# A change to a kernel

A Trainium2 kernel in raw Bass. Each change is traced through the code before it is run; then its result is given, and at the end why.

## The inputs

From the reference program:

~~~python
kernel_name = 'mk_flamingo_gated_d4_seqx_r4_8a89f1'
~~~

The reference program's inputs, by name, type and shape:

~~~text
x: float32 [8, 256, 256]
ctx_768: float32 [8, 256, 192]
mask_BxS_bk0: bool [8, 256]
g_xattn: float32 [4]
g_ffn: float32 [4]
L0_xattn_Wv: float32 [128, 256]
L0_xattn_bv: float32 [128]
L0_xattn_Wt: float32 [128, 192]
L0_xattn_bt: float32 [128]
L0_ffn_router_w: float32 [8, 256]
L0_ffn_router_b: float32 [8]
L0_ffn_w1: float32 [8, 256, 1024]
L0_ffn_b1: float32 [8, 1024]
L0_ffn_w2: float32 [8, 1024, 256]
L0_ffn_b2: float32 [8, 256]
L0_ffn_gamma: float32 [256]
L0_ffn_beta: float32 [256]
L1_xattn_Wq: float32 [256, 256]
L1_xattn_Wkv: float32 [512, 192]
L1_ffn_Wg: float32 [8, 256]
L1_ffn_W1: float32 [8, 682, 256]
L1_ffn_W2: float32 [8, 682, 256]
L1_ffn_W3: float32 [8, 256, 682]
L2_xattn_w_q: float32 [256, 1024]
L2_xattn_w_k: float32 [192, 1024]
L2_xattn_w_v: float32 [192, 1024]
L2_xattn_w_o: float32 [1024, 256]
L2_xattn_b_o: float32 [256]
L2_ffn_gate_w: float32 [8, 256]
L2_ffn_gate_bias: float32 [8]
L2_ffn_w1: float32 [8, 256, 256]
L2_ffn_w3: float32 [8, 256, 256]
L2_ffn_w2: float32 [8, 256, 256]
L2_ffn_sw1: float32 [512, 256]
L2_ffn_sw3: float32 [512, 256]
L2_ffn_sw2: float32 [256, 512]
L3_xattn_Wq: float32 [256, 256]
L3_xattn_bq: float32 [256]
L3_xattn_Wk: float32 [192, 256]
L3_xattn_bk: float32 [256]
L3_xattn_Wv: float32 [192, 256]
L3_xattn_bv: float32 [256]
L3_xattn_Wo: float32 [256, 256]
L3_xattn_bo: float32 [256]
L3_ffn_g_info: float32 [12, 2, 256]
L3_ffn_W_qkv: float32 [256, 768]
L3_ffn_W_proj: float32 [256, 256]
L3_ffn_b_proj: float32 [256]
~~~

## The kernel

This version passes the check below. Parts that the changes do not touch are left out, as marked.

~~~python
import math
from collections import defaultdict
from contextlib import ExitStack
import concourse.bass as bass
from concourse import mybir
F32 = mybir.dt.float32
U8 = mybir.dt.uint8
I32 = mybir.dt.int32
F32R = mybir.dt.float32r
ALU = mybir.AluOpType
ACT = mybir.ActivationFunctionType
AXX = mybir.AxisListType.X
RMAX = bass.bass_isa.ReduceOp.max
P = 128
B, S, D = 8, 256, 256
T = S // P
NT = B * T
DC = D // P
CTX, CK = 192, 96
NH = 16
# ... lines 21 to 26 left out
BLOCKS = 8 * XROWS // 512 + 8
F1T = -(-F1 // P)
F2 = 256
NE = 8
# ... lines 31 to 38 left out
class Wide:
# ... lines 40 to 42 left out
        self.heads, self.pairs, self.last = NH * B, NH * B // 4, NH * B + 8
        self.rooms, self.place, self.used = (5, 6, 7), {}, [0, 0, 0]
# ... lines 45 to 50 left out
    def jobs(self, i):
        u, r = i // 4 + self.AHEAD, i % 4
        jobs = [("kvq"[r], u)] if r < 3 and 0 <= u < self.pairs else []
# ... lines 54 to 62 left out
        self.banks, self.rooms = ((0, 1), (5, 6, 7)) if self.proj else ((0, 1, 5), (6, 7))
        self.top, self.vs = (50 if own else 48), 17
        self.packs = 16 * (10 if own else 6)
        self.base = defaultdict(int)
# ... lines 67 to 79 left out
        self.total = {"ct": 16 * B, "cs": 2 * B, "xs": B, "ws": 6, "qs": B, "ks": B, "xh": B, "kh": B, "qh": B, "st": NH * B,
                      "s": NH * B, "e": NH * B, "cl": NH * B, "oc": 2 * B, "pv": 4 * B, "ones": 16 * 6,
                      "mx": NH * B, "nh": 2 * B, "um": B, "ux": B}
# ... lines 83 to 101 left out
L3X = Packed("l3x", 0.25, bias=True, clip=True)
# ... lines 103 to 105 left out
class Mix:
    def __init__(self, name, f, ring, parts, slots, shared):
        self.name, self.f, self.ring, self.parts, self.slots, self.shared = name, f, ring, parts, slots, shared
        self.ft = -(-f // P)
        self.first = NBLK if shared else 0
        self.jobs = [tuple(range(shared))] * self.first + [(shared + k,) for k in range(NE + DYN)]
        self.sets = shared + NE + DYN
        self.tiles = [[(w, h) for w in job for h in range(self.ft)] for job in self.jobs]
# ... lines 114 to 127 stand in the diff
        for q in range(ring):
            for part in range(parts):
                self.total[f"w{q + ring * part}"] = 16 * len(range(q, self.sets, ring))
    def loaded(self, w, part):
        q = f"w{w % self.ring + self.ring * part}"
        return q, self.base[q] + 16 * (w // self.ring + 1)
# ... lines 134 to 136 left out
L1F = Mix("l1f", F1, 2, 2, 8, 0)
L2F = Mix("l2f", F2, 5, 1, 5, 2)
# ... lines 139 to 152 left out
class Chain:
    def __init__(self, eng, sem, base=0):
        self.eng, self.sem, self.base, self.k, self.total = eng, sem, base, 0, base
    def loop(self, i, per):
        self.total = self.base = self.total + self.k
        self.base = self.total + i * per
# ... lines 159 to 162 left out
        self.base, self.k = self.total, 0
    def link(self, ins):
        self.k += 1
        ins.then_inc(self.sem, 1)
        self.eng.wait_ge(self.sem, self.base + self.k)
def build(nc, a, out, layers=8):
    ctx = ExitStack()
    with ctx:
        def sb(name, shape, dt=F32):
            return ctx.enter_context(nc.sbuf_tensor(name, shape, dt))
# ... lines 173 to 190 left out
        w13 = under("w13", [P, n13])
# ... lines 192 to 229 left out
        ew = under("ew", [P, 2, EW])
        ewl = sb("ewl", [P, 2, EW], F32R)
# ... lines 232 to 239 stand in the diff
        def weights(e, s, w, part=None):
            flat = e[:, :, :].rearrange("p u w -> p (u w)")
            o, size, up = w % s.ring * expert_size(s.f), expert_size(s.f), expert_size(s.f) - s.ft * D
            return flat[:, slice(o, o + size) if s.parts == 1 else slice(o, o + up) if part == 0 else slice(o + up, o + size)]
        def expert(s, w):
            f = s.f
            full, part = f // P * P, DC * P if f % P else 0
            n, cuts = DC * full, []
            for e in (ewh, ewl):
                o = w % s.ring * expert_size(f)
                e = e[:, :, :].rearrange("p u w -> p (u w)")[:, o:o + expert_size(f)]
                cuts.append((e[:, 0:n].rearrange("p (c f) -> p c f", c=DC),
                             e[:, n:2 * n].rearrange("p (c f) -> p c f", c=DC),
                             e[:, 2 * n:2 * n + part].rearrange("p (c f) -> p c f", c=DC) if part else None,
                             e[:, 2 * n + part:expert_size(f)].rearrange("p (c f) -> p c f", c=-(-f // P))))
# ... lines 255 to 260 stand in the diff
        ct = sb("ct", [CK, 2, S])
        bst = sb("bst", [P, T, 6]); mv = sb("mv", [P, T, 2]); rstd = sb("rstd", [P, T])
        qT = arena[:, 0:8 * S].rearrange("p (g s) -> p g s", g=8)
        kT = arena[:, 8 * S:16 * S].rearrange("p (g s) -> p g s", g=8)
        on = [sb(f"on{t}", [P, D]) for t in range(T)]
        xt2 = arena[:, ARENA - DC * S:ARENA].rearrange("p (c s) -> p c s", c=DC)
# ... lines 267 to 273 left out
        rooms = {}
        for s in (L1F, L2F):
# ... lines 276 to 282 left out
            if s.shared:
                halves = [arena[:, n + 2048 + k * 512:n + 2560 + k * 512] for k in range(4)]
                seconds, r.all = arena[:, n + 1024:n + 2048], arena[:, n:n + NT * D]
            else:
                halves = [arena[:, n + 1024:n + 1536]] + [w13[:, k * 512:k * 512 + 512] for k in range(3)]
                seconds, r.all = w13[:, 1536:2560], arena[:, 0:NT * D]
# ... lines 289 to 295 stand in the diff
            n = math.prod(shape)
            return [split[:, o + k * n:o + (k + 1) * n] for k in range(3)]
        both_ = ewl[:, :, :].rearrange("p u w -> p (u w)")
        wq2, wk2 = (both_[0:r, 4 * inner * k:4 * inner * (k + 1)].rearrange("p (w c f) -> p w c f", w=2, c=2)
                    for k, r in ((0, P), (1, CK)))
        wv2 = split[0:CK, 8192:8192 + 4 * inner].rearrange("p (w c f) -> p w c f", w=2, c=2)
# ... lines 302 to 315 left out
        idle = sb("idle", [P, 3])
        pidle = sb("pidle", [P, 1])
        norms = sb("norms", [P, 2 * T])
        diag = arena[:, 7680:7680 + T * P].rearrange("p (t q) -> p t q", t=T)
        mhalf = sb("mhalf", [P, 2 * NH]); minus1 = sb("minus1", [P, T])
        strict = sb("strict", [P, P])
# ... lines 322 to 328 stand in the diff
        dyni = sb("dyni", [P, 2, NE], I32)
        ebase = sb("ebase", [P, 4, NE])
        more = sb("more", [P, 4, NE])
        lg = sb("lg", [P, NT, NE]); sel = sb("sel", [P, NT, NE]); gm = sb("gm", [P, NT])
# ... lines 333 to 336 left out
        kinds = sb("kinds", [P, 2, T, B, 2])
        zeros = sb("zeros", [P, 1, S]); umax = sb("umax", [P, 1])
# ... lines 339 to 350 stand in the diff
                   "xh", "kh", "qh", "um", "ux", "dve")
# ... lines 352 to 358 stand in the diff
        sm = group("sim", "q", "sq", "qc", "prod", "sums", "sqrt", "dve", "pool")
        table = nc.dram_tensor("rows_by_expert", (BLOCKS, 512, D), F32, kind="Internal").ap()
        block = ctx.enter_context(nc.Block())
        n_phase = {"l0x": 1, "l0f": 2, "l1x": 3, "l1f": 4, "l2x": 5, "l2f": 6, "l3x": 7, "sim": 8, "l3f": 9}
        order = [["l0x"], ["l0f"], ["l1x"], ["l1f"], ["l2x"], ["l2f"], ["l3x"], ["sim", "l3f"]]
        run = [n for l in order[:layers] for n in l]
        asked, requests = {}, 0
# ... lines 366 to 377 left out
        def _(sp):
            sp.dma_start(x[:, :, :], a["x"].rearrange("b (t p) d -> p (b t) d", p=P)).then_inc(g["x_in"], 16)
            for dst, src in ((w0v[:, :, :], a["w0v"]), (w0t[:, :, :], a["w0t"]), (b0v[:, :], a["b0v"]),
                             (b0t[:, :], a["b0t"]), (gates_x[:, :], a["g_xattn"].partition_broadcast(P)),
                             (gates_f[:, :], a["g_ffn"].partition_broadcast(P))):
                sp.dma_start(dst, src).then_inc(g["w0_in"], 16)
            def contexts(name, sem_in, sem_used, per):
                if n_phase[name] > 1:
                    sp.wait_ge(g["phase"], n_phase[name] - 1)
                sp.dma_start(ct[:, :, :], a["ctxT"][0, :, :, :]).then_inc(sem_in, 16)
                with sp.Fori(1, B) as n:
                    sp.wait_ge(sem_used, n * per)
                    sp.dma_start(ct[:, :, :], a["ctxT"][n, :, :, :]).then_inc(sem_in, 16)
            contexts("l0x", l0x["ct"], l0x["vt"], 1)
            def load_set(s, w, src):
                n = w - s.shared
                if n < 0:
                    src = src[NE + w, :, :]
                elif n < NE:
                    src = src[n, :, :]
                else:
                    e = sp.value_load(dyni[0:1, 0, n - NE:n - NE + 1], min_val=0, max_val=NE - 1)
                    src = src[bass.ds(e, 1), :, :].rearrange("o p w -> (o p) w")
                up = expert_size(s.f) - s.ft * D
                for part in range(s.parts):
                    cols = slice(0, expert_size(s.f)) if s.parts == 1 else (slice(0, up), slice(up, expert_size(s.f)))[part]
                    sp.dma_start(weights(ew, s, w, part), src[:, cols]).then_inc(mo[s.loaded(w, part)[0]], 16)
            def first_experts(s, src):
                if not s.shared:
                    sp.wait_ge(g["phase"], n_phase[s.name] - 1)
                else:
                    b, k = L2X.place["q", L2X.pairs - 1]
                    sp.wait_ge(wx[f"mp{b}"], k + 1)
                for w in range(s.ring):
                    load_set(s, w, src)
            def experts(s, src):
# ... lines 414 to 419 left out
                def rows_for(k):
                    e = k - s.first
                    if e == 0:
                        sp.wait_ge(m["sc"], at["sc"] + 16 * 2 * NT)
# ... lines 424 to 521 left out
        def _(pool):
# ... lines 523 to 533 left out
            pool.wait_ge(g["consts"], 11)
            done = [11]
            def select(t, fill, base, pattern, cm, op=ALU.not_equal):
                pool.wait_ge(g["consts"], done[0])
                nc.gpsimd.affine_select(out=t, in_=t, compare_op=op, fill=fill, base=base,
                                        pattern=pattern, channel_multiplier=cm).then_inc(g["consts"], 1)
# ... lines 540 to 549 left out
            pool.wait_ge(g["consts"], done[0])
            nc.gpsimd.memset(strict[:, :], 1.0).then_inc(g["consts"], 1)
            done[0] += 1
            select(strict[:, :], 0.0, 0, [[1, P]], -1, ALU.is_gt)
            pool.wait_ge(g["consts"], done[0])
            nc.gpsimd.memset(within[:, :, :], 1.0).then_inc(g["consts"], 1)
            pool.wait_ge(g["consts"], done[0] + 1)
            nc.gpsimd.memset(within[:, :, 0:1], 0.0).then_inc(g["consts"], 1)
            done[0] += 2
            for e in range(NE):
                for row, value in enumerate((e * XROWS, e * (XROWS // 512) + 1, e, NE * XROWS // 512 + e)):
                    nc.gpsimd.memset(ebase[:, row, e:e + 1], float(value)).then_inc(g["consts"], 1)
                    done[0] += 1
            g["n_consts"] = done[0]
            pool.dma_start(w01, a["w01"]).then_inc(g["w0f_in"], 16)
            pool.dma_start(w02, a["w02"]).then_inc(g["w0f_in"], 16)
# ... lines 566 to 570 left out
            later = [(raw1[:, 0, :, :], a["wq_l3x"]), (raw1[0:CK, 1, :, :], a["wk_l3x"]), (raw1[0:CK, 2, :, :], a["wv_l3x"])]
            later2 = [(raw2[0], a["wq_l2x"]), (raw2[1], a["wk_l2x"]), (raw2[2], a["wv_l2x"]), (wo["l2x"], a["wo_l2x"])]
# ... lines 573 to 578 left out
            for dst, src in loads:
                pool.dma_start(dst, src).then_inc(g["att_in"], 16)
            g["n_loads"] = len(loads)
            def root(m, k, out_, in_, power):
                pool.wait_ge(g["rq"], m["asked"] + k)
                nc.gpsimd.tensor_tensor(out_, in_, power, ALU.pow).then_inc(g["rd"], 1)
            def split_packed(s):
# ... lines 586 to 588 left out
                for dst, r, w in cuts:
                    nc.gpsimd.tensor_copy(dst[0:r, 0, :, :], raw[0:r, w, :, :]).then_inc(m["ws"], 1)
                pool.wait_ge(m["ws"], at["ws"] + 3)
                for dst, r, w in cuts:
                    nc.gpsimd.tensor_tensor(dst[0:r, 1, :, :], raw[0:r, w, :, :], dst[0:r, 0, :, :], ALU.subtract)\
                        .then_inc(m["ws"], 1)
            def packing(s):
                m, at = pk, s.base
                pool.wait_ge(g["phase"], n_phase[s.name] - 1)
                def used(what, n):
# ... lines 599 to 604 stand in the diff
                        pool.wait_ge(m["ct"], at["ct"] + 16 * p + 16)
                        if p > 0:
                            used("v", p - 1)
                        nc.gpsimd.tensor_copy(cT16[:, 0, :, :], ct[:, :, :]).then_inc(m["cs"], 1)
                        pool.wait_ge(m["cs"], at["cs"] + 2 * p + 1)
                        nc.gpsimd.tensor_tensor(cT16[:, 1, :, :], ct[:, :, :], cT16[:, 0, :, :], ALU.subtract)\
# ... lines 611 to 616 stand in the diff
                    for part in range(s.parts):
                        q, n = s.loaded(w, part)
                        k = w * s.parts + part
                        whole, low, high = (weights(t, s, w, part) for t in (ew, ewl, ewh))
                        pool.wait_ge(m[q], n)
                        nc.gpsimd.tensor_copy(high, whole).then_inc(m["wh"], 1)
                        pool.wait_ge(m["wh"], at["wh"] + k + 1)
                        nc.gpsimd.tensor_tensor(low, whole, high, ALU.subtract).then_inc(m["ws"], 1)
                all_rows = table.rearrange("b s d -> (b s) d")
                pool.wait_ge(g["phase"], n_phase[s.name] - 1)
# ... lines 627 to 631 left out
                pool.wait_ge(m["sl"], at["sl"] + 1)
                for t in range(NT):
                    for w in range(2):
# ... lines 635 to 661 stand in the diff
                    if n > 0:
                        b, k = s.place["v", 4 * n - 1]
                        pool.wait_ge(m[f"mp{b}"], k + 1)
                    pool.wait_ge(m["ct"], 16 * n + 16)
                    nc.gpsimd.tensor_copy(cT2[:, 0, :, :], ct[:, :, :]).then_inc(m["cs"], 1)
                    pool.wait_ge(m["cs"], 2 * n + 1)
                    nc.gpsimd.tensor_tensor(cT2[:, 1, :, :], ct[:, :, :], cT2[:, 0, :, :], ALU.subtract)\
                        .then_inc(m["cs"], 1)
                def normalise(i):
                    total = esum[:, i % NH, :]
                    pool.wait_ge(m["e"], i + 1)
                    nc.gpsimd.tensor_tensor(total, total, minus1[:, 0:T], ALU.pow).then_inc(m["psum"], 1)
                    pool.wait_ge(m["psum"], i + 1)
# ... lines 675 to 686 stand in the diff
                        normalise(i)
            for name in run:
                if name == "l0x":
                    root(l0x, 1, rstda[:, :], rstda[:, :], mhalf[:, 0:NT])
                    with pool.Fori(0, B) as n:
                        root(l0x, n + 2, norms[:, :], norms[:, :], mhalf[:, 0:2 * T])
# ... lines 693 to 711 left out
        def _(dve):
            V = nc.vector
            stt, ts, tt = V.scalar_tensor_tensor, V.tensor_scalar, V.tensor_tensor
            def root(m, k, ins):
                ins.then_inc(g["rq"], 1)
                dve.wait_ge(g["rd"], m["asked"] + k)
# ... lines 718 to 731 left out
            def all_stats(ch, m, first=B - 1):
# ... lines 733 to 739 left out
                root(m, 1, ts(rstda[:, :], mva[:, :, 1], LN_EPS, None, ALU.add))
            def normalise(n, b):
                for t in range(T):
                    r = bass.ds(n * T + t, 1)
                    ts(xnb(b, t), x[:, n * T + t, :], mva[:, r, 0], rstda[:, r],
# ... lines 745 to 750 stand in the diff
                V.memset(idle[:, 2:3], 0.0).then_inc(l0x["fin"], 1)
                normalise(0, 0)
                def finish(n, b):
# ... lines 754 to 758 left out
                    V.memset(idle[:, 1:2], 0.0).then_inc(l0x["fin"], 1)
# ... lines 760 to 774 left out
                V.memset(idle[:, 0:1], 0.0).then_inc(g["phase"], 1)
            def feed_forward():
# ... lines 777 to 779 left out
                def step(n, b, first, last):
# ... lines 781 to 788 left out
                    V.memset(idle[:, 1:2], 0.0).then_inc(l0f["yc"], 1)
# ... lines 790 to 796 left out
                V.memset(idle[:, 0:1], 0.0).then_inc(g["phase"], 1)
            def wide(s, gi):
# ... lines 799 to 804 left out
                def statistics(n):
# ... lines 806 to 811 left out
                    ts(rstd[:, :], mv[:, :, 1], LN_EPS, None, ALU.add).then_inc(g["rq"], 1)
                def normal(n):
                    dve.wait_ge(g["rd"], asked[s.name] + n + 1)
                    if n > 0:
                        made(("x", n - 1))
                    for t in range(T):
                        ts(xn[:, t, :], x[:, n * T + t, :], mv[:, t, 0:1], rstd[:, t:t + 1],
                           ALU.subtract, ALU.mult).then_inc(g["xn"], 1)
                def maximum(i):
                    dve.wait_ge(m["s"], i + 1)
                    V.tensor_reduce(nmax[:, i % NH, :], bank[i % 2][:, :].rearrange("p (t k) -> p t k", t=T),
                                    AXX, ALU.max, negate=True).then_inc(m["mx"], 1)
                def turned(j):
                    dve.wait_ge(m["pT"], j + 1)
                    if j >= 4:
                        dve.wait_ge(m["pv"], (j - 4) // 2 + 1)
                    V.tensor_copy(probT[j % 4], bank[2 + j % 2][:, :]).then_inc(m["pTc"], 1)
                def low_keys(u):
                    from_, done, _ = made(("k", u))
                    dve.wait_ge(m["kh"], u + 1)
                    if u >= 3:
                        dve.wait_ge(m["s"], 4 * (u - 2))
                    src = from_[:, :].rearrange("p (g s) -> p g s", g=2)
                    tt(keys2[u % 3][:, 1, :, :], src, keys2[u % 3][:, 0, :, :], ALU.subtract).then_inc(done, 1)
                def low_queries(u):
                    from_, done, _ = made(("q", u))
                    dve.wait_ge(m["qh"], u + 1)
                    if u >= 3:
                        dve.wait_ge(m["s"], 4 * (u - 2))
                    src = from_[:, :].rearrange("p (g s) -> p g s", g=2)
                    stt(queries2[u % 3][:, 1, :, :], src, s.qscale, queries2[u % 3][:, 0, :, :], ALU.mult, ALU.subtract)\
                        .then_inc(done, 1)
                def low_rows(n):
                    from_, done, _ = made(("x", n))
                    dve.wait_ge(m["xh"], n + 1)
# ... lines 847 to 850 left out
                def finish(n):
# ... lines 852 to 854 left out
                    tt(halves(sum_), halves(from_[:, :]),
                       bo[s.name][:, :].rearrange("p (o d) -> p o d", o=1).broadcast_to([P, T, D]), ALU.add).then_inc(done, 1)
# ... lines 857 to 862 stand in the diff
                    if 0 <= i < s.heads:
                        maximum(i)
                    if 0 <= i - s.LAG < s.heads:
                        turned(i - s.LAG)
                    for what, n in s.jobs(i - 1):
                        if what == "k":
                            low_keys(n)
                        if what == "q":
                            low_queries(n)
# ... lines 872 to 877 stand in the diff
                    if i % 16 == 7 and 0 <= i // 16 - 1:
                        finish(i // 16 - 1)
                    if i % 16 == 8 and 0 <= i // 16 - 1:
                        stats_of(i // 16 - 1)
                V.memset(idle[:, 0:1], 0.0).then_inc(g["phase"], 1)
            def packing(s, gi):
# ... lines 884 to 893 left out
                def statistics(n):
# ... lines 895 to 900 left out
                    ts(rstd[:, :], mv[:, :, 1], LN_EPS, None, ALU.add).then_inc(g["rq"], 1)
                def normal(n):
                    dve.wait_ge(g["rd"], asked[s.name] + n + 1)
# ... lines 904 to 907 left out
                    for t in range(T):
                        ts(xn[:, t, :], x[:, n * T + t, :], mv[:, t, 0:1], rstd[:, t:t + 1],
                           ALU.subtract, ALU.mult).then_inc(g["xn"], 1)
                def maximum(n, h):
# ... lines 912 to 914 left out
                    V.tensor_reduce(nmf[:, c, :, j, r], bank[s.banks[i % len(s.banks)]][:, :]
                                    .rearrange("p (t k) -> p t k", t=T), AXX, ALU.max, negate=True).then_inc(m["mx"], 1)
                def maxima(n, c):
                    dve.wait_ge(m["mx"], at["mx"] + n * NH + 8 * c + 8)
# ... lines 919 to 928 left out
                    tt(low, whole, high, ALU.subtract).then_inc(m["nh"], 1)
                def low_part(what, n, hl, bias=None):
# ... lines 931 to 943 left out
                    src = from_[:, :].rearrange("p (k s) -> p k s", k=2)
                    if what == "q" and s.own:
# ... lines 946 to 952 left out
                        tt(qx[:, 1, :, :], qxf[:, :, :], qx[:, 0, :, :], ALU.subtract).then_inc(m["ux"], 1)
                    high, low = hl[:, 0, :, :], hl[:, 1, :, :]
                    if bias is None:
                        tt(low, src, high, ALU.subtract).then_inc(m[parts], 1)
# ... lines 957 to 961 left out
                    V.memset(idle[:, 1:2], 0.0).then_inc(done, 1)
                def register_maxima(n):
# ... lines 964 to 967 left out
                    V.tensor_reduce(umax[0:NX, :], from_[0:NX, 0:S], AXX, ALU.max, negate=True).then_inc(m["um"], 1)
# ... lines 969 to 997 left out
                def finish(n):
# ... lines 999 to 1003 left out
                    ch.link(stt(x[:, n * T:(n + 1) * T, :], halves(both[:, :]), gate, x[:, n * T:(n + 1) * T, :],
                                ALU.mult, ALU.add))
                def clipped(i):
# ... lines 1007 to 1012 stand in the diff
                    for h in range(NH):
                        if s.clip and 0 <= n * NH + h - 1 < B * NH:
# ... lines 1015 to 1036 left out
                            outputs(n - 1, 1)
                        if h == 9 and n + 3 < B:
                            low_part("xT", n + 3, xT16)
# ... lines 1040 to 1045 stand in the diff
                        if h == 14 and n + 4 < B:
                            normal(n + 4)
                if s.proj:
# ... lines 1049 to 1052 left out
                V.memset(idle[:, 0:1], 0.0).then_inc(g["phase"], 1)
                return at["dve"] + ch.k
            def mixture(s, gi):
# ... lines 1056 to 1061 left out
                dve.wait_ge(m["lg"], at["lg"] + B)
# ... lines 1063 to 1067 left out
                V.memset(idle[:, 0:1], 0.0).then_inc(m["gd"], 1)
                if s.shared:
                    dve.wait_ge(m["ga"], at["ga"] + 1)
# ... lines 1071 to 1088 left out
                V.memset(idle[:, 0:1], 0.0).then_inc(m["mk"], 1)
                ch.link(tt(second[:, :, :], lg[:, :, :], larger[:, :, :], ALU.subtract))
                both = (larger, second)
                if not s.shared:
                    dve.wait_ge(m["ga"], at["ga"] + 1)
# ... lines 1094 to 1099 left out
                part = [scr[:, w * NT * NE:(w + 1) * NT * NE].rearrange("p (t e) -> p t e", e=NE) for w in range(3)]
                dve.wait_ge(m["rk"], at["rk"] + 1)
# ... lines 1102 to 1114 left out
                V.memset(idle[:, 0:1], 0.0).then_inc(m["sl"], 1)
# ... lines 1116 to 1133 left out
                ch.link(V.tensor_reduce(dynf[:, 0, :], p3[0], AXX, ALU.add))
                ch.link(V.tensor_reduce(dynf[:, 1, :], p3[2], AXX, ALU.add))
                ch.link(stt(value, dynf[:, 0, :], NE - 0.5, ebase[:, 3, :], ALU.is_gt, ALU.mult))
                ch.link(tt(dynf[:, 1, :], dynf[:, 1, :], value, ALU.add))
                ch.link(ts(dynf[:, 0, :], dynf[:, 0, :], NE - 1.0, None, ALU.min))
                ch.link(V.tensor_copy(dyni[:, :, :], dynf[:, :, :]))
# ... lines 1140 to 1146 stand in the diff
                        dve.wait_ge(m["xh"], at["xh"] + 2 * k + c + 1)
                        ins = tt(low[:, c, :], bank[6 + c][:, :], high[:, c, :], ALU.subtract)
                    ins.then_inc(m["xl"], 1)
                def hidden(k, i):
# ... lines 1151 to 1160 left out
                    tt(lo, whole, hi, ALU.subtract).then_inc(m["hid"], 1)
# ... lines 1162 to 1164 left out
                for k in range(len(s.jobs)):
# ... lines 1166 to 1171 left out
                    if k < s.first:
                        for i in range(2):
                            dve.wait_ge(m["y"], at["y"] + 2 * k + i + 1)
                            for j in range(2):
                                t = 4 * k + 2 * i + j
                                ins = stt(x[:, t, :], bank[4 + i][:, j * D:(j + 1) * D], tgf[:, gi:gi + 1], x[:, t, :],
# ... lines 1178 to 1192 stand in the diff
                V.memset(idle[:, 0:1], 0.0).then_inc(g["phase"], 1)
            def guide():
# ... lines 1195 to 1197 left out
                V.memset(idle[:, 2:3], 0.0).then_inc(sm["qc"], 1)
# ... lines 1199 to 1204 left out
                def step(n, b, first, last):
# ... lines 1206 to 1215 left out
                    V.tensor_reduce(ssq[:, heads], by_head(sq[b]), AXX, ALU.add).then_inc(sm["qc"], 1)
                steps(dve, step, ch, 1)
                dve.wait_ge(sm["qc"], B + 1)
                V.memset(idle[:, 0:1], 0.0).then_inc(sm["sums"], 1)
# ... lines 1220 to 1283 left out
        def _(act):
            A = nc.scalar.activation
            def copy(dst, src):
                return A(dst, src, ACT.Copy)
# ... lines 1288 to 1323 left out
                    copy(keys2[u % 3][:, 0, :, :], groups(from_)).then_inc(m["kh"], 1)
# ... lines 1325 to 1328 left out
                    A(queries2[u % 3][:, 0, :, :], groups(from_), ACT.Copy, scale=s.qscale).then_inc(m["qh"], 1)
# ... lines 1330 to 1352 left out
                    copy(oT2[:, u % 4 * 2:u % 4 * 2 + 2, :], groups(bank[4])).then_inc(m["oc"], 1)
# ... lines 1354 to 1367 left out
            def packing(s):
# ... lines 1369 to 1434 left out
                if s.own:
                    from_, done = made("masks", 0)
                    copy(masks[:, :, :], halves(from_[0:16, :])).then_inc(done, 1)
# ... lines 1438 to 1463 left out
            def mixture(s):
                m, r, at = mo, rooms[s.name], s.base
                for n in range(B):
                    if n >= 2:
                        act.wait_ge(m["lg"], at["lg"] + n - 1)
                    turned(s.name, n, n % 2)
                act.wait_ge(m["gd"], at["gd"] + 1)
                A(sel[:, :, :], sel[:, :, :], ACT.Exp).then_inc(m["ga"], 1)
                def high_part(k):
                    act.wait_ge(m["tp"], at["tp"] + k + 1)
                    for c in range(DC):
                        copy(r.xt[k % 2][0][:, c, :], bank[6 + c][:, :]).then_inc(m["xh"], 1)
# ... lines 1476 to 1482 left out
                def results(k):
                    e = k - s.first
                    for i in range(2):
                        act.wait_ge(m["y"], at["y"] + 2 * k + i + 1)
                        if e >= 2 and i == 0:
                            act.wait_ge(m[f"ys{e % 2}"], at[f"ys{e % 2}"] + 32 * (e // 2))
                        copy(r.y[(2 * e + i) % 4], bank[4 + i][:, :].rearrange("p (t d) -> p t d", d=D)).then_inc(m["yo"], 1)
# ... lines 1490 to 1492 left out
                for k in range(len(s.jobs)):
                    for i in range(1, len(s.tiles[k])):
                        silu(k, i)
                    if k + 2 < len(s.jobs):
                        high_part(k + 2)
                    if k + 1 < len(s.jobs):
                        silu(k + 1, 0)
# ... lines 1500 to 1511 stand in the diff
                    if not last:
                        turned("sim", n + 1, 1 - b)
# ... lines 1514 to 1520 left out
            act.wait_ge(g["w0_in"], 16 * 6)
            A(tgx[:, :], gates_x[:, :], ACT.Tanh).then_inc(g["tanh"], 1)
            A(tgf[:, :], gates_f[:, :], ACT.Tanh).then_inc(g["tanh"], 1)
            similarity()
            act.wait_ge(g["consts"], g["n_consts"])
            act.dma_start(table.rearrange("b s d -> (b s) d").rearrange("(p k) d -> p k d", p=P),
                          zeros[:, 0:1, :].broadcast_to([P, BLOCKS * 512 // P, D])).then_inc(g["zero"], 16)
            act.wait_ge(g["att_in"], 16 * g["n_loads"])
# ... lines 1529 to 1540 left out
        def _(pe):
# ... lines 1542 to 1554 left out
            def similarity():
# ... lines 1556 to 1561 left out
                def step(n, b, first, last):
# ... lines 1563 to 1567 left out
                    pe.wait_ge(l0x["ct"], n * 16 + 16)
# ... lines 1569 to 1610 left out
            def wide(s):
# ... lines 1612 to 1620 left out
                def keys(u):
                    pe.wait_ge(m["cs"], 2 * (u // 4) + 2)
# ... lines 1623 to 1638 left out
                def values_of(u):
                    pe.wait_ge(m["cs"], 2 * (u // 4) + 2)
# ... lines 1641 to 1650 left out
                        for c in range(DC):
                            ins = tr(to[:, c * S + t * P:c * S + (t + 1) * P], xn[:, t, c * P:(c + 1) * P], ident[:, :])
                    ins.then_inc(done, 1)
# ... lines 1654 to 1659 stand in the diff
                                 start=c == 0, stop=c == 7)
                    if t == T - 1:
# ... lines 1662 to 1675 left out
                def turn_probs(j):
                    pe.wait_ge(m["pn"], j + 1)
                    if j >= 2:
                        pe.wait_ge(m["pTc"], j - 1)
# ... lines 1680 to 1684 left out
                    ins.then_inc(m["pT"], 1)
                def values(gr):
                    pe.wait_ge(m["pTc"], 2 * gr + 2)
# ... lines 1688 to 1691 left out
                    if gr >= 2 and gr % 2 == 0:
                        pe.wait_ge(m["oc"], u)
                    for kt in range(T):
                        for j in range(2):
                            h = 2 * gr + j
                            ins = mm(bank[4][j * 64:j * 64 + 64, gr % 2 * S:gr % 2 * S + S],
                                     values2[u // 2 % 3][:, kt, h % 8 * 64:h % 8 * 64 + 64],
# ... lines 1699 to 1706 stand in the diff
                    if 0 <= i - s.LAG < s.heads:
                        turn_probs(i - s.LAG)
                    for what, n in s.jobs(i):
# ... lines 1710 to 1721 left out
            def packing(s):
# ... lines 1723 to 1736 left out
                def split_in(n):
                    if s.own:
                        pe.wait_ge(m["xs"], at["xs"] + n + 1)
                    else:
                        pe.wait_ge(m["cs"], at["cs"] + 2 * n + 2)
# ... lines 1742 to 1831 left out
                def outputs_turned(n):
# ... lines 1833 to 1837 left out
                    for c in range(DC):
                        part = to[:, c * P:(c + 1) * P]
# ... lines 1840 to 1935 left out
            def mixture(s, wg):
# ... lines 1937 to 1963 left out
                def turned(k):
                    if k < s.first:
                        src = r.all[:, 4 * k:4 * k + 4, :]
                    else:
                        q, n = s.rows_in(k)
                        pe.wait_ge(m[q], n)
                        src = r.rows[(k - s.first) % 2]
# ... lines 1971 to 1978 left out
                def up(k, i):
                    w, h = s.tiles[k][i]
                    n = s.a0[k] + i
                    w1, w2, ends, _ = zip(*expert(s, w))
# ... lines 1983 to 2053 left out
def kernel(**inputs):
# ... lines 2055 to 2079 left out
    shared = [(n["L2_ffn_sw1"][F2 * e:F2 * e + F2], n["L2_ffn_sw3"][F2 * e:F2 * e + F2],
# ... lines 2081 to 2116 left out
~~~

## The check

Each version is built for the chip and then run in the instruction-level simulator with its race detector on. The run must end, and the outputs must be finite and agree with the reference within bounds. A version can fail by a data race, a semaphore race, a deadlock, NaN or inf, wrong values, a read of memory that it has not written, or a refusal by the build. The simulator fills memory that was never written with NaN and refuses most reads of bytes that still belong to an earlier tile. The race detector takes semaphore waits and drains, with what follows from them, as order. Queue order serves between TensorE's matmuls and transposes, except in the row-tile case below; on another engine it does not order a compute instruction's write after an earlier compute instruction's read, whatever the distance. It also counts as data races, when nothing orders them, two engines on one PSUM bank and 32-partition quadrant, reads included; two matmuls from different row tiles of one tiling mode into one bank and quadrant; and two Pool instructions in which different Q7 cores both read or both write the same 16 partitions, the cores being counted from each operand's start partition. A wait on an engine's compute instruction covers its earlier compute instructions. Most reads of SBUF or PSUM bytes last written under another tensor's name are refused, padding included.

## Change 1, to the kernel above

~~~diff
--- before.py
+++ after.py
@@ -114,14 +114,14 @@
         self.a0 = [sum(len(t) for t in self.tiles[:k]) for k in range(len(self.jobs) + 1)]
         self.job_of = [k for k, t in enumerate(self.tiles) for _ in t]
         self.base = defaultdict(int)
-        self.total = {"lg": B, "gd": 1, "ga": 1, "rk": 1, "mk": 1, "sl": 1, "dy": 1, "sc": 16 * 2 * NT,
+        self.total = {"lg": B, "cb": B, "gd": 1, "ga": 1, "rk": 1, "mk": 1, "sl": 1, "dy": 1, "sc": 16 * 2 * NT,
                       "wh": parts * self.sets, "ws": parts * self.sets,
                       "tp": len(self.jobs), "xh": 2 * len(self.jobs), "xl": len(self.jobs), "y": 2 * len(self.jobs),
                       "yo": 2 * len(self.jobs)}
         for n in ("a", "sil", "prod", "hid"):
             self.total[n] = self.a0[-1]
-        for q in range(4):
-            self.total[f"gt{q}"] = 16 * 2 * NT // 4
+        for q in range(2):
+            self.total[f"gt{q}"] = 16 * 2 * NT // 2
         for q in range(2):
             self.total[f"xg{q}"] = 16 * len(range(q, NE + DYN, 2))
             self.total[f"ys{q}"] = 32 * len(range(q, NE + DYN, 2))
@@ -232,8 +232,6 @@
         w2 = under("w2", [P, 2, EW])
         ewh = sb("ewh", [P, 2, EW], F32R)
         inner = NH * 64
-        raw2 = [w2[0:r, u, o:o + 2 * inner].rearrange("p (c f) -> p c f", c=2)
-                for r, u, o in ((P, 0, 0), (CK, 0, 2 * inner), (CK, 1, 0))]
         wo["l2x"] = w2[:, 1, 2 * inner:4 * inner].rearrange("p (c f) -> p c f", c=8)
         w01 = ew[:, 0, 0:DC * F0 // 2 * 2].rearrange("p (c f) -> p c f", c=DC)
         w02 = ew[:, 1, 0:F0 // P * D].rearrange("p (c f) -> p c f", c=F0 // P)
@@ -255,6 +253,8 @@
             return cuts
         ARENA = 16384
         arena = under("arena", [P, ARENA])
+        raw2 = [t.rearrange("p (c f) -> p c f", c=2) for t in
+                (arena[:, 13824:13824 + 2 * inner], w2[0:CK, 1, 2 * inner:4 * inner], w2[0:CK, 1, 0:2 * inner])]
         split = sb("split", [P, ARENA], F32R)
         xn = sb("xn", [P, T, D])
         xt = sb("xt", [P, DC, S])
@@ -289,7 +289,7 @@
             r.rows = [t.rearrange("p (t d) -> p t d", d=D) for t in (arena[:, n:n + 1024], seconds)]
             r.all = r.all.rearrange("p (t d) -> p t d", d=D)
             r.y = [t.rearrange("p (t d) -> p t d", d=D) for t in halves]
-            r.back = arena[:, 0:2 * NT * D].rearrange("p (t d) -> p t d", d=D)
+            r.back = w13[:, 0:8 * D].rearrange("p (b t w d) -> p b t w d", b=2, t=T, w=2)
         scr = sb("scr", [P, NT * NE * NE])
         sil = [sb(f"sil{k}", [P, 512]) for k in range(2)]
         def threes(o, *shape):
@@ -322,7 +322,7 @@
         second = sb("second", [P, NT, NE])
         upto = sb("upto", [P, NE, NT])
         within = sb("within", [P, NE, NT])
-        gw = sb("gw", [P, 2, NT])
+        gw = {n: sb(f"gw_{n}", [P, 2, NT]) for n in ("l1f", "l2f")}
         slf = sb("slf", [P, 2, NT])
         sli = sb("sli", [P, 2, NT], I32)
         dynf = sb("dynf", [P, 2, NE])
@@ -339,12 +339,12 @@
         hm = sb("hm", [P, 2, NH]); bm = sb("bm", [P, NH]); rsel = sb("rsel", [P, NREG]); wcol = sb("wcol", [P, 1])
         def xnb(b, t):
             return xn[:, t, :] if b == 0 else on[t][:, :]
-        names = ("x_in", "w0_in", "w0f_in", "att_in", "consts", "tanh", "phase", "out_done", "w3_in", "w2a_in", "w2b_in",
+        names = ("x_in", "w0_in", "w0f_in", "att_in", "consts", "tanh", "phase", "out_done", "w3_in", "w2a_in", "w2b_in", "w2c_in",
                  "xn", "xnT", "xt", "rq", "rd", "zero", "masked")
         g = {n: sem(n) for n in names}
         def group(p, *ns):
             return {n: sem(f"{p}_{n}") for n in ns}
-        wx = group("l2x", "ct", "cs", "ws", "xh", "kh", "qh", "s", "mx", "e", "psum", "pn", "pT", "pTc", "pv", "oc", "dve",
+        wx = group("l2x", "ct", "cs", "wh", "wl", "xh", "kh", "qh", "s", "mx", "e", "psum", "pn", "pT", "pTc", "pv", "oc", "dve",
                    "mp0", "mp1", "mp2", "mf0", "mf1", "mf2")
         pk = group("pk", "ct", "cs", "xs", "ws", "qs", "ks", "st", "s", "e", "cl", "oc", "pv", "ones", "pl0", "pl1", "pl2", "kl0", "kl1", "kl2",
                    "nl00", "nl01", "nl10", "nl11", "mx", "nh", "mp0", "mp1", "mp2", "mf0", "mf1", "mf2",
@@ -352,7 +352,7 @@
         packs = {s.name: s for s in (L1X, L3X, L3F)}
         l0x = group("l0x", "fin", "ct", "vt", "vtc", "dots", "dg", "rows", "dve")
         l0f = group("l0f", "yc", "h", "hc", "y", "dve")
-        mo = group("mo", "lg", "gd", "ga", "rk", "mk", "sl", "dy", "sc", "gt0", "gt1", "gt2", "gt3",
+        mo = group("mo", "lg", "gd", "ga", "rk", "mk", "sl", "dy", "sc", "gt0", "gt1", "cb",
                    "w0", "w1", "w2", "w3", "w4", "wh", "ws", "xg0", "xg1", "ys0", "ys1", "tp", "xh", "xl",
                    "a", "sil", "prod", "hid", "y", "yo", "dve")
         L2F.base.update(L1F.total)
@@ -599,6 +599,8 @@
                     b, k = s.place[what, n]
                     pool.wait_ge(m[f"mp{b}"], at[f"mp{b}"] + k + 1)
                 root({"asked": asked[s.name]}, 1, rstd[:, :], rstd[:, :], mhalf[:, 0:T])
+                if s is L3X:
+                    gather(L2F, 2)
                 for n in range(-3, B):
                     p = n + 3
                     if p < B and not s.own:
@@ -611,6 +613,17 @@
                             .then_inc(m["cs"], 1)
                     if p + 1 < B:
                         root({"asked": asked[s.name]}, p + 2, rstd[:, :], rstd[:, :], mhalf[:, 0:T])
+                    if s is L3X and p + 3 < B:
+                        gather(L2F, p + 3)
+            def gather(s, n):
+                if n > 1:
+                    pool.wait_ge(mo["cb"], s.base["cb"] + n - 1)
+                for t in range(T):
+                    for w in range(2):
+                        nc.gpsimd.indirect_dma_start(
+                            rooms[s.name].back[:, n % 2, t, w, :], None, table.rearrange("b s d -> (b s) d"),
+                            bass.IndirectOffsetOnAxis(ap=sli[:, w, n * T + t:n * T + t + 1], axis=0))\
+                            .then_inc(mo[f"gt{n % 2}"], 16)
             def mixture(s):
                 m, r, at = mo, rooms[s.name], s.base
                 def split_set(w):
@@ -635,27 +648,26 @@
                         nc.gpsimd.indirect_dma_start(
                             all_rows, bass.IndirectOffsetOnAxis(ap=sli[:, w, t:t + 1], axis=0), r.all[:, t, :], None)\
                             .then_inc(m["sc"], 16)
+                if not s.shared:
+                    pool.dma_start(*later2[0]).then_inc(g["w2a_in"], 16)
+                else:
+                    for dst, src in later:
+                        pool.dma_start(dst, src).then_inc(g["w3_in"], 16)
                 for w in range(s.ring, s.sets):
                     split_set(w)
                 if not s.shared:
-                    for sem_, jobs, pairs in (("w2b_in", 14, later2[2:4]), ("w2a_in", 15, later2[0:2])):
-                        pool.wait_ge(m["y"], at["y"] + 2 * jobs)
-                        for dst, src in pairs:
-                            pool.dma_start(dst, src).then_inc(g[sem_], 16)
-                for q in range(2):
-                    pool.wait_ge(m[f"ys{q}"], at[f"ys{q}"] + s.total[f"ys{q}"])
-                for t in range(NT):
-                    for w in range(2):
-                        nc.gpsimd.indirect_dma_start(
-                            r.back[:, 2 * t + w, :], None, all_rows,
-                            bass.IndirectOffsetOnAxis(ap=sli[:, w, t:t + 1], axis=0)).then_inc(m[f"gt{t // 4}"], 16)
-                if not s.shared:
-                    for dst, src in later:
-                        pool.dma_start(dst, src).then_inc(g["w3_in"], 16)
+                    pool.wait_ge(m["y"], at["y"] + 2 * 14)
+                    for dst, src in later2[1:3]:
+                        pool.dma_start(dst, src).then_inc(g["w2b_in"], 16)
                 elif "l3x" in run:
                     pool.wait_ge(g["w3_in"], 16 * 3)
                     pool.wait_ge(m["y"], at["y"] + s.total["y"])
                     split_packed(L3X)
+                    pool.wait_ge(pk["ws"], L3X.base["ws"] + 6)
+                for q in range(2):
+                    pool.wait_ge(m[f"ys{q}"], at[f"ys{q}"] + s.total[f"ys{q}"])
+                gather(s, 0)
+                gather(s, 1)
             def wide(s):
                 m = wx
                 def context(n):
@@ -675,12 +687,17 @@
                     p3 = probs[i % 4].rearrange("p (t k) -> p t k", t=T)
                     nc.gpsimd.tensor_tensor(p3, p3, total.rearrange("p (t o) -> p t o", o=1).broadcast_to([P, T, S]),
                                             ALU.mult).then_inc(m["pn"], 1)
-                pool.wait_ge(m["ws"], 6)
+                pool.wait_ge(m["wl"], 3)
                 context(0)
                 root({"asked": asked[s.name]}, 1, rstd[:, :], rstd[:, :], mhalf[:, 0:T])
+                pool.dma_start(*later2[3]).then_inc(g["w2c_in"], 16)
+                gather(L1F, 2)
                 for i in range(s.FIRST, s.heads):
                     if i % 16 == 3 and 1 <= (i + 13) // 16 < B:
-                        root({"asked": asked[s.name]}, (i + 13) // 16 + 1, rstd[:, :], rstd[:, :], mhalf[:, 0:T])
+                        n = (i + 13) // 16
+                        root({"asked": asked[s.name]}, n + 1, rstd[:, :], rstd[:, :], mhalf[:, 0:T])
+                        if n + 2 < B:
+                            gather(L1F, n + 2)
                     if i % 16 == 6 and 1 <= (i + 10) // 16 < B:
                         context((i + 10) // 16)
                     if i >= 0:
@@ -745,6 +762,15 @@
                        ALU.subtract, ALU.mult).then_inc(g["xn"], 1)
             def add_to_x(n, t, branch, scalar):
                 return stt(x[:, n * T + t, :], branch, scalar, x[:, n * T + t, :], ALU.mult, ALU.add)
+            def combine(s, n, ch):
+                dve.wait_ge(mo[f"gt{n % 2}"], s.base[f"gt{n % 2}"] + 64 * (n // 2 + 1))
+                for w in range(2):
+                    for t in range(T):
+                        r = n * T + t
+                        ins = stt(x[:, r, :], rooms[s.name].back[:, n % 2, t, w, :], gw[s.name][:, w, r:r + 1], x[:, r, :],
+                                  ALU.mult, ALU.add)
+                    ch.link(ins)
+                V.memset(idle[:, 1:2], 0.0).then_inc(mo["cb"], 1)
             def similarity():
                 ch = Chain(dve, l0x["dve"])
                 all_stats(ch, l0x, 0)
@@ -857,6 +883,7 @@
                     dve.wait_ge(done, count)
                     ch.link(stt(x[:, n * T:(n + 1) * T, :], halves(sum_), tgx[:, gi:gi + 1], x[:, n * T:(n + 1) * T, :],
                                 ALU.mult, ALU.add))
+                combine(L1F, 0, ch)
                 statistics(0)
                 normal(0)
                 for i in range(s.FIRST, s.last):
@@ -872,6 +899,7 @@
                         if what == "x":
                             low_rows(n)
                     if i % 16 == 1 and 1 <= (i + 15) // 16 < B:
+                        combine(L1F, (i + 15) // 16, ch)
                         statistics((i + 15) // 16)
                     if i % 16 == 5 and 1 <= (i + 11) // 16 < B:
                         normal((i + 11) // 16)
@@ -1007,6 +1035,8 @@
                     dve.wait_ge(m["e"], at["e"] + i + 1)
                     ts(pT16[i % 8][:, :], pT16[i % 8][:, :], math.exp(FALL), math.exp(RAISE), ALU.max, ALU.min)\
                         .then_inc(m["cl"], 1)
+                if s is L3X:
+                    combine(L2F, 0, ch)
                 statistics(0)
                 normal(0)
                 for n in range(-3, B + 1):
@@ -1040,6 +1070,8 @@
                         if h == 10 and s.own and 0 <= n + 2 < B:
                             register_rows(n + 2)
                         if h == 11 and n + 4 < B:
+                            if s is L3X:
+                                combine(L2F, n + 4, ch)
                             statistics(n + 4)
                         if h == 13 and n + 3 < B:
                             low_part("k", n + 3, khl, bk3 if s.bias else None)
@@ -1140,7 +1172,7 @@
                 V.memset(idle[:, 0:1], 0.0).then_inc(m["dy"], 1)
                 for w in range(2):
                     ch.link(tt(part[w], sel[:, :, :], both[w][:, :, :], ALU.mult))
-                    ch.link(V.tensor_reduce(gw[:, w, :], part[w], AXX, ALU.add))
+                    ch.link(V.tensor_reduce(gw[s.name][:, w, :], part[w], AXX, ALU.add))
                 def low_part(k):
                     high, low = r.xt[k % 2]
                     for c in range(DC):
@@ -1178,15 +1210,12 @@
                                           ALU.mult, ALU.add)
                             ins.then_inc(m["yo"], 1)
                 if not s.shared and "l2x" in run:
-                    for k, w in enumerate((2, 0, 1)):
-                        dve.wait_ge(wx["ws"], 2 * k + 1)
+                    for k, w in enumerate((2, 1, 0)):
+                        dve.wait_ge(wx["wh"], k + 1)
                         dst = (wq2, wk2, wv2)[w]
-                        tt(dst[:, 1, :, :], raw2[w], dst[:, 0, :, :], ALU.subtract).then_inc(wx["ws"], 1)
-                for t in range(NT):
-                    if t % 4 == 0:
-                        dve.wait_ge(m[f"gt{t // 4}"], at[f"gt{t // 4}"] + 16 * 8)
-                    for w in range(2):
-                        ch.link(stt(x[:, t, :], r.back[:, 2 * t + w, :], gw[:, w, t:t + 1], x[:, t, :], ALU.mult, ALU.add))
+                        tt(dst[:, 1, :, :], raw2[w], dst[:, 0, :, :], ALU.subtract).then_inc(wx["wl"], 1)
+                for q in range(2):
+                    dve.wait_ge(m[f"ys{q}"], at[f"ys{q}"] + s.total[f"ys{q}"])
                 s.total["dve"] = ch.k
                 if not s.shared:
                     L2F.base["dve"] = at["dve"] + ch.k
@@ -1500,12 +1529,11 @@
                     if k >= s.first:
                         results(k)
                 if not s.shared and "l2x" in run:
-                    for w, loaded in ((2, "w2b_in"), (0, "w2a_in"), (1, "w2a_in")):
-                        act.wait_ge(g[loaded], 16 * 2)
-                        if w != 2:
-                            act.wait_ge(wx["ws"], 2 if w == 0 else 4)
+                    act.wait_ge(g["w2a_in"], 16)
+                    act.wait_ge(g["w2b_in"], 16 * 2)
+                    for w in (2, 1, 0):
                         dst = (wq2, wk2, wv2)[w]
-                        copy(dst[:, 0, :, :], raw2[w]).then_inc(wx["ws"], 1)
+                        copy(dst[:, 0, :, :], raw2[w]).then_inc(wx["wh"], 1)
             def guide():
                 turned("sim", 0)
                 def step(n, b, first, last):
@@ -1654,6 +1682,7 @@
                 def projected(n, t):
                     to, done = room(("y", n))
                     if t == 0:
+                        pe.wait_ge(g["w2c_in"], 16)
                         pe.wait_ge(m["oc"], 4 * n + 4)
                     for c in range(8):
                         ins = mm(to[:, t * D:(t + 1) * D], oT2[:, c, t * P:(t + 1) * P], wo[s.name][:, c, :],
@@ -1699,8 +1728,7 @@
                                      probT[h % 4][:, kt * S:(kt + 1) * S], start=kt == 0, stop=kt == T - 1)
                     ins.then_inc(m["pv"], 1)
                 pe.wait_ge(g["phase"], n_phase[s.name] - 1)
-                pe.wait_ge(m["ws"], 6)
-                pe.wait_ge(g["w2b_in"], 16 * 2)
+                pe.wait_ge(m["wl"], 3)
                 for i in range(s.FIRST, s.last):
                     if 0 <= i < s.heads:
                         scores(i)
~~~

### Trace

1. The hunks, in order.
- Mix totals: "cb" of B=8 is added; "gt0..3" (16·2·16/4=128 each) become "gt0","gt1" at 256 each.
- raw2[0] moves from `w2[0:P,0,0:2048]` to `arena[:,13824:15872]`; raw2[1] moves to `w2[0:CK,1,2048:4096]`, the columns of wo["l2x"]; raw2[2] stays at `w2[0:CK,1,0:2048]`.
- r.back shrinks from arena to `w13[:,0:2048]`, shaped (b=2,t=2,w=2,d=256).
- gw becomes one tensor per layer. Semaphores "w2c_in", "wh", "wl", "cb" are added; "ws" of wx and gt2, gt3 go.
- Pool: a gather helper; gathers spread over L2X and L3X; the loads in mixture are reordered.
- DVE: combine helper; it runs before statistics; the mixture's tail now waits on ys only.
- ACT: the high parts run in order 2,1,0. PE: w2c_in is awaited in projected, wl replaces ws.

2. Gather counts. Each gather(s,n) issues T·2=4 DMAs of 16 on gt{n%2}, 64 in all. Combine waits `base + 64*(n//2+1)`: n=0 gives 64 on gt0, n=1 gives 64 on gt1, n=2 gives 128, n=7 gives 256 on gt1. The total per q is 16·32/2=256, four gathers of 64. L2F.base takes L1F.total, so L2F starts at 256. These agree. Can gather 2 fill gt0 before gather 0's combine? gather(2) first waits for cb >= base+1, raised after combine 0, so at most one gather per semaphore is in flight.

3. Slot reuse of back. gather n writes slot n%2, last read by combine n-2. The wait is `s.base["cb"] + n - 1`, which is combine n-2 finished (n-1 combines). combine ends with `ch.link(ins)` per w, then a memset raising cb. The link waits on the second stt (t=1); a wait on an engine's compute instruction covers its earlier compute instructions. Within one w, t=0 and t=1 touch different x rows; w=1 reads x after the link. Order is sound. The memset writes idle[:,1:2], as other DVE memsets do; same-engine write after write on idle: in combine it sits after the link, so earlier DVE writes are complete.

4. Gather schedule in wide. Before the loop: gather(L1F,2), which waits cb>=1. Pool's earlier steps: `wl>=3`, context(0), root(…,1). root waits rq from DVE statistics(0), which comes after combine 0, so cb>=1 is met. In the loop, at i%16==3 with n=(i+13)//16: i=3 gives n=1, root 2, then gather 3, needing cb>=2, raised by combine 1 at DVE i=1 before statistics(1). Root 2 needs statistics(1), later than combine 1. The last is n=5: gather 7, cb>=6, combine 5 already done. Then n=6,7 no gather. combine n at DVE i=16n-15 needs gather n, issued at Pool i=16(n-2)-13, one block earlier. At n=2, gather 2 is issued before the loop. No cycle shows: gather 3 at Pool i=3 precedes combine 3 at DVE i=33.

5. Packing, L3X. After root 1: gather(L2F,2), needing cb base+1; DVE has combine 0 before statistics(0). In the loop n=-3..: p=0: root 2, gather 3. Root 2 needs the second statistics, which is `statistics(n + 4)` at n=-3 h=11, i.e. batch 1, after combine 1. Gather 3 needs cb>=2, met. p=4: root 6, gather 7, needing cb>=6, met by combine 5. p+3<8 ends there. combine 7 at n=3 reads gather 7. Combine indices n+4 = 1..7, each once. Counts agree with cb total 8.

6. Does x finish before others read it? In wide, finish(i//16-1) also adds to x of an earlier batch, already combined; statistics(n) reads x of batch n after combine, whose last link covers it. L2X reads x elsewhere only through xn and in `stats_of`, which comes after that batch's finish. In L3X the same, and L3X's finish(n) comes after normal(n). "sim"/phase readers follow the phase. If layers stop early combines would be lost, but run at layers=8 holds l2x and l3x; the loop takes `order[:8]`, which ends at "l3x". The order list has nine entries for sim and l3f, with phases 8 and 9; order has 8 lists, the last ["sim","l3f"], so all run. L3X exists in `packs` as (L1X,L3X,L3F); its own flag is not set, since only name, 0.25, bias, clip are given.

7. w13 as r.back. w13's tenants: L1F halves 1..3 at `w13[:, k*512...]` for k=0..2 (0:1536), seconds at 1536:2560. r.back 0:2048 overlaps y slots and half of rows[1]. gather(s,0) comes after `pool.wait_ge(m["ys{q}"], … total)`, so all output scatters, which read y, are complete and y writes before them. rows[1] (1536:2560) is read by PE transposes, which precede those outputs: y of job k follows tp, and PE's reads complete before the matmuls and ACT's copy that feed the ys DMAs. rows[1] writes were awaited by PE. So the ordering holds in L1F. For L2F, rooms lie in arena, so w13 has only the L1F-time rows; but what else lives under w13? `w13 = under("w13", [P, n13])`, and what it underlies is left out. The name suggests wq/wk/wv for l3x: raw1, loaded by `later` through w3_in. raw1's definition is left out (lines 192 to 229). This is the crucial question for the next step.

8. raw1 against back. `later` loads raw1[:,0], raw1[0:CK,1], raw1[0:CK,2]. Formerly they were issued at the end of L1F's mixture after the gathers into arena; now in L2F's mixture after the row scatters, which follow the last L1F gather/combine in phase l2x. The move fits raw1 sharing w13 with back, since L1F's gathers run through L2X. In L2F, split_packed(L3X) reads raw1 and `pool.wait_ge(pk["ws"], L3X.base["ws"] + 6)` is placed before gather(s,0), closing raw1's reads before back overwrites them. `later` at L2F: Pool has waited `phase >= n_phase-1`=5, so combine 7 of L1F is done. That closes the overlap whichever place raw1 has in w13. Is w13 also used by L2X? Its wide buffers (probs, keys2, …) lie in lines left out; the gathers during L2X would collide with such, and no printed line shows one.

9. split_packed waits: w3_in 48 in total and y total. In split_packed `m["ws"] >= at+3` then 6: Pool copies write L3X's packed weights in a destination not printed, previously at the same point after y total. Formerly the gathers were before; back in arena is unrelated. pk ws base+6: total "ws" 6, consistent with six Pool increments.

10. raw2[0] in arena 13824:15872 loaded at L1F by `later2[0]` right after the scatter of rows. L1F arena tenants: r.all = arena[0:4096] when not shared; rows at n.. with n left out, first halves at n+1024:n+1536. xt2 = arena[16384-512=15872:16384], just after 15872, so raw2[0] stops short of it. The L1F n, r.xt and others of lines 276 to 282 are left out. Pool's L1F start waits phase 3, which is L1X done. 13824 written while L1F works: r.xt must be F32R so in split, likely; not shown. When raw2[0] is read: ACT copy after w2a_in, DVE subtract. The next arena users, in L2X, start after wl>=3 for Pool and PE. ACT's copies are its own, but ACT could write arena in L2X before DVE's tt(0)? ACT needs PE's work, which waits wl>=3. DVE is itself.

11. raw2[1], raw2[2] in w2, after y of 14 jobs. Formerly these waits were 14 for later2[2:4] and 15 for later2[0:2]; w2 slots: L1F ring 2 sets, w2 is under ewh or ew? `w2 = under("w2",[P,2,EW])`, and ew `under("ew",...)`. later2[2:4] at 14 covered raw2[2] and wo, in `w2[:,1,0:4096]`; raw2[1] now occupies wo's place, same columns, still after 14. L1F: NE+DYN jobs; u=1 half corresponds to ring slot 1 only if expert_size equals EW. With ring 2 parts 2, the old guard of 14 covers u=1 columns. Which slot the 14-job wait frees depends on DYN (left out): presumably 16 sets, jobs 0..15, slot 0 last used by job 14, slot 1 by 15. y>=28 means jobs 0..13 complete, so slot 1 last was set 13, with set 15 still to load into slot 1! Under DYN=8, that would load raw2 over slot 1; yet passing code did it, so the count is 15 sets or w2 is another buffer. With DYN=7 there are 15 jobs, 0..14: job 14 in slot 0, job 13 last in slot 1; wait 14 frees slot 1 and 15 frees slot 0. This matches the old code exactly. raw2[1] in u=1 is thus freed by 14.

12. wo["l2x"] load (later2[3]) goes to `w2[:,1,2048:4096]`, over raw2[1]. It is issued in wide after `wl>=3`, so ACT's and DVE's reads of raw2[1] are done: DVE's tt raises wl in order 2,1,0, and each followed wh for its ACT copy. PE's projected waits `w2c_in>=16` before mm. Is raw2 in w2 readable under its name? The DMA writes and reads are all slices of w2. wo is [P,8,256], 2048 columns; fine.

13. Destinations of the high/low parts: wq2, wk2 in ewl (flat 0:4·inner·2 = 8192), wv2 in split 8192:12288. ACT copies order 2,1,0 now all after w2a and w2b and after ACT's last results. ewl is read by PE as low weights in the last L1F job. Formerly w=2 first needed w2b (y of 14), w=0,1 needed w2a (y of 15, all jobs). Now w2a_in has no y wait at all, and w2b only 14 jobs. ACT writes wk2 and wq2 high parts into ewl slots while job 14 may read slot 0. ACT's own order: results(14) waits `m["y"] >= 2·14+1+1` = 30 before its copies, so ACT has observed both y increments of job 14. PE matmuls complete in order, so reads of ewl by job 14 are done. Pool's split writes to ewl were observed through PE. That closes it for ACT; DVE waits wh, after ACT. wv2 in split is guarded the same way.

14. ring 2 slot 0 in ewl: written by Pool split_set for w=14 before PE read it; ordered. DVE's tt writes `dst[:,1]` of ewl after wh, which follows y. Engine legality: ACT copying F32 arena to F32R, as before; raw2[0] has P partitions, wq2 P; wk2 CK from raw2[1] CK. Matching shapes (2,1024) against dst[:,0] (c=2,f=1024). later2[0] source wq_l2x into [128,2,1024]; same shape as before.

15. Mixture tail on DVE: `m["ys{q}"] >= total` then phase. What did the earlier gt wait give phase? Phase then meant gathers done; now ys ensures scatters out of y are complete before L2X reuses the rooms. at here is base. Gathers 0,1 remain in flight past the phase into back in w13, and read `table` and sli. L2F's mixture rewrites sli, table later after combine 7. But table's scatters "sc" in L2F come after phase 6-1. Fine. For L2X and L3X, sp loading into ew (first_experts for L2F) occurs during L2X; ew is under something; not w13 as printed.

16. gw: combine of L1F uses gw["l1f"], written by chain in L1F on DVE. scr, slf unaffected. sli in L2F is written by DVE after L1F's combines, which awaited gathers. rooms: `r.back` for each; the line names `rooms[s.name].back` exist for both.

17. GPSIMD gathers interplay with root: m["asked"] counts unchanged. Is asked dependent on order? Not on where the gathers stand. Pool waiting cb in gather before normalise steps: at DVE i=16n-15 combine needs a gather already issued, so no cycle. The table reads at gather 0 need all scatters into table complete: Pool waits ys total and "sc" through PE rows. L1F takes all its rows from `table`; fine. Zeroing is earlier.

18. L2F's back at w13 while L3X runs: L3X packing's raw1 is done. Does L3X, SIM or L3F load into w13 during L3X (w3_in only three)? L3F weights are loaded by lines left out; no printed line puts them in w13. `first_experts(L2F)` with r.rows in arena likewise. At L2F start, gather(L1F,7) was awaited by combine 7.

19. Weighing. Counts, slot reuse and the dropped ws chain close on printed lines; the moved weights rest in part on DYN and on lines left out. The risks left are tenants of w13 in L2X and L3X and of arena 13824:15872 in L1F, whose definitions are left out. The riskiest access is the gather into w13 over raw1, closed by `pool.wait_ge(pk["ws"], L3X.base["ws"] + 6)`. The forecast is a pass, with a data race as the likeliest failure.

Verdict before the run: it passes the check (chance of passing: 72 in 100).

### Result

The version passed the check. It also gave the right result on a Trainium2 chip.

## Why change 1 passed

A near version failed with a data race:

~~~text
RaceCondition: Single-core race (core 0)
WRITE(w13) without proper synchronization with prior op READ(w13) which is Pool instruction #620, but this WRITE is only synchronized with Pool instructions through #619. The current op is SDMA packets on SWDGE queue 0 (qPoolDynamic) engines 0,1,2,3,4,5,6,7,8,9,10,11,12,13,14,15 (#129 on engine 0).
Prior Instruction I-2840 :  PL TensorTensor wait:S[pk_ws]>=9 out=[dt.float32r@wqs16_set+512:[[1024, 128], [1, 512]]] in=[dt.float32@w13_set:[[2560, 128], [1, 512]], dt.float32r@wqs16_set:[[1024, 128], [1, 512]]] op=AluOpType.subtract  update:S[pk_ws]++1
[cut]
~~~

From that version to this one:

~~~diff
--- before.py
+++ after.py
@@ -664,4 +664,5 @@
                     pool.wait_ge(m["y"], at["y"] + s.total["y"])
                     split_packed(L3X)
+                    pool.wait_ge(pk["ws"], L3X.base["ws"] + 6)
                 for q in range(2):
                     pool.wait_ge(m[f"ys{q}"], at[f"ys{q}"] + s.total[f"ys{q}"])
~~~

The tightest place is the tail of `mixture` for L2F on Pool. `split_packed(L3X)` ends with subtracts that read raw1, and nothing inside it waits for them: its only printed wait is `at["ws"] + 3`, before the subtracts. Then `gather(s, 0)` writes `r.back`, which is `w13[:, 0:8 * D]`. `pool.wait_ge(pk["ws"], L3X.base["ws"] + 6)` holds the gather until all six copies and subtracts have completed.

The near version lacks only that line. Its message shows the Pool subtract, `wait:S[pk_ws]>=9`, reading `w13_set` over 512 columns, so the base is 6 and the full count 12. The SWDGE write to w13, likely the first DMA of gather 0, was ordered only through #619, while the read is #620. So raw1 does lie in w13, and the ys waits do not cover that read.

The deciding rule comes from the check's text and the message: outside TensorE, queue order does not order a compute or DMA write after an earlier compute instruction's read. The GPSIMD page agrees that completion gates only what waits on the semaphore. Before the change the gathers stood ahead of `split_packed` and wrote arena, not w13.

In the other direction, L2F issues `later` after phase 5, and so after L1F's combine 7.

The trace in hindsight. Step 8 decided it, and step 19 named the very access and line that the near version lacks.

Two false spots. Step 4, "one block earlier": the gather is at i=16n-45 and the combine at i=16n-15, 30 trips, almost two blocks; the conclusion stands. Step 6, "ends at "l3x"" and "nine entries": `order` has eight lists (nine names), so `order[:8]` ends with `["sim", "l3f"]`, as the same step then says.

Step 10's "DVE is itself" leans on queue order, which the check does not accept there for a write after a read; the links in `combine(L1F, 0, ch)`, which follow the subtracts, cover them. Step 11 guesses DYN, and steps 13 and 14 take job 14 as last from it. Steps 7 and 8 guessed raw1's place; the message settles w13. Step 10 guessed the other tenants of arena. The pass settles for the simulator the doubts on w13 and arena.

To carry over. When a DMA destination moves onto a buffer that the issuing engine's own last compute instructions read, look for a wait on the completion of those last reads; a wait between the copies and the subtracts does not cover the subtracts.
